# Start-up reordering around the first mix: the aggregated-bias split moved to the Vector engine, with up-weight splits, expert folding and warm-up matmuls rescheduled

A Trainium2 kernel in raw Bass, reviewed for correctness before it was run.

## The reference

~~~python
import numpy as np
import jax
import jax.numpy as jnp
def _softmax(x, axis=-1):
    return jax.nn.softmax(x, axis=axis)
def _gelu(x):
    return jax.nn.gelu(x, approximate=True)
def _silu(x):
    return jax.nn.silu(x)
def _sigmoid(x):
    return jax.nn.sigmoid(x)
def _layernorm(x, axis=-1, eps=1e-05):
    m = jnp.mean(x, axis=axis, keepdims=True)
    v = jnp.var(x, axis=axis, keepdims=True)
    return (x - m) / jnp.sqrt(v + eps)
def _scatter_add(tgt, idx, src, axis=0):
    return tgt.at[idx].add(src)
def _segment_sum(src, seg, n):
    return jax.ops.segment_sum(src, seg, n)
kernel_name = 'mk_adaln_ffn_d1_seqx_r8_42eab4'
def setup_inputs(seed: int=0):
    np.random.seed(seed)
    _w = jnp.asarray
    def _rec_inputs():
        import jax
        import jax.numpy as jnp
        _rk = jax.random.key(seed)
        x = -0.000125 + 0.9999 * jax.random.normal(jax.random.fold_in(_rk, 1), (64, 32, 512), jnp.float32)
        _lenS = 32 - jax.random.randint(jax.random.fold_in(_rk, 7), (64,), 0, max(1, 32 // 4) + 1, jnp.int32)
        _lenS2 = 32 - jax.random.randint(jax.random.fold_in(_rk, 8), (64,), 0, max(1, 32 // 4) + 1, jnp.int32)
        cond_128 = 0.0061147 + 1.02565 * jax.random.normal(jax.random.fold_in(_rk, 11), (64, 128), jnp.float32)
        return (x, cond_128)
    x, cond_128 = _rec_inputs()
    def _L0_cond_setup():
        import jax, jax.numpy as jnp
        import numpy as np
        K = 8
        T = 1.0
        D_EMBD = 128
        IN_C = 32
        OUT_C = 32
        BS = 32
        H = 512
        HID = 128
        key = jax.random.key(seed)
        ks = jax.random.split(key, 10)
        s = lambda fan_in: 1.0 / np.sqrt(fan_in)
        return {'x': jax.random.normal(ks[0], (BS, IN_C, H), dtype=jnp.float32), 'embedding': jax.random.normal(ks[1], (BS, D_EMBD), dtype=jnp.float32), 'W0': jax.random.normal(ks[2], (D_EMBD, HID), dtype=jnp.float32) * s(D_EMBD), 'b0': jnp.zeros((HID,), dtype=jnp.float32), 'W1': jax.random.normal(ks[3], (HID, HID), dtype=jnp.float32) * s(HID), 'b1': jnp.zeros((HID,), dtype=jnp.float32), 'W2': jax.random.normal(ks[4], (HID, K), dtype=jnp.float32) * s(HID), 'b2': jnp.zeros((K,), dtype=jnp.float32), 'weight': jax.random.normal(ks[5], (K, OUT_C, IN_C, 1), dtype=jnp.float32) * s(IN_C), 'bias_k': jax.random.normal(ks[6], (K, OUT_C), dtype=jnp.float32) * 0.1}
    _L0_cond_all = _L0_cond_setup()
    _L0_cond_in = {k: v for k, v in _L0_cond_all.items() if k in ('W0', 'b0', 'W1', 'b1', 'W2', 'b2', 'weight', 'bias_k')}
    del _L0_cond_all
    def _L0_ffn_setup():
        import jax, jax.numpy as jnp
        import numpy as np
        HID, INT, LAT, NE, K = (512, 1024, 256, 8, 2)
        LN_EPS = 1e-05
        def _layernorm(x, gamma, beta):
            mu = jnp.mean(x, axis=-1, keepdims=True)
            var = jnp.var(x, axis=-1, keepdims=True)
            return (x - mu) * jax.lax.rsqrt(var + LN_EPS) * gamma + beta
        key = jax.random.key(seed)
        ks = jax.random.split(key, 8)
        s = lambda d: 1.0 / np.sqrt(d)
        return {'hidden_states': jax.random.normal(ks[0], (4, 256, HID), jnp.float32), 'gate_w': jax.random.normal(ks[1], (HID, NE), jnp.float32) * s(HID), 'up_w': jax.random.normal(ks[2], (HID, INT), jnp.float32) * s(HID), 'down_w': jax.random.normal(ks[3], (INT, HID), jnp.float32) * s(INT), 'fc1_w': jax.random.normal(ks[4], (HID, LAT), jnp.float32) * s(HID), 'fc2_w': jax.random.normal(ks[5], (LAT, HID), jnp.float32) * s(LAT), 'expert_w': jax.random.normal(ks[6], (LAT, LAT), jnp.float32), 'ln_gamma': jnp.ones((HID,), jnp.float32), 'ln_beta': jnp.zeros((HID,), jnp.float32)}
    _L0_ffn_all = _L0_ffn_setup()
    _L0_ffn_in = {k: v for k, v in _L0_ffn_all.items() if k in ('gate_w', 'up_w', 'down_w', 'fc1_w', 'fc2_w', 'expert_w', 'ln_gamma', 'ln_beta')}
    del _L0_ffn_all
    return {'x': x, 'cond_128': cond_128, 'L0_cond_W0': _L0_cond_in['W0'], 'L0_cond_b0': _L0_cond_in['b0'], 'L0_cond_W1': _L0_cond_in['W1'], 'L0_cond_b1': _L0_cond_in['b1'], 'L0_cond_W2': _L0_cond_in['W2'], 'L0_cond_b2': _L0_cond_in['b2'], 'L0_cond_weight': _L0_cond_in['weight'], 'L0_cond_bias_k': _L0_cond_in['bias_k'], 'L0_ffn_gate_w': _L0_ffn_in['gate_w'], 'L0_ffn_up_w': _L0_ffn_in['up_w'], 'L0_ffn_down_w': _L0_ffn_in['down_w'], 'L0_ffn_fc1_w': _L0_ffn_in['fc1_w'], 'L0_ffn_fc2_w': _L0_ffn_in['fc2_w'], 'L0_ffn_expert_w': _L0_ffn_in['expert_w'], 'L0_ffn_ln_gamma': _L0_ffn_in['ln_gamma'], 'L0_ffn_ln_beta': _L0_ffn_in['ln_beta']}
def reference(x, cond_128, L0_cond_W0, L0_cond_b0, L0_cond_W1, L0_cond_b1, L0_cond_W2, L0_cond_b2, L0_cond_weight, L0_cond_bias_k, L0_ffn_gate_w, L0_ffn_up_w, L0_ffn_down_w, L0_ffn_fc1_w, L0_ffn_fc2_w, L0_ffn_expert_w, L0_ffn_ln_gamma, L0_ffn_ln_beta):
    import jax
    import jax.numpy as jnp
    def _L0_cond_ref(x, embedding, W0, b0, W1, b1, W2, b2, weight, bias_k):
        import jax, jax.numpy as jnp
        import numpy as np
        K = 8
        T = 1.0
        D_EMBD = 128
        IN_C = 32
        OUT_C = 32
        BS = 32
        H = 512
        HID = 128
        h = jax.nn.gelu(embedding @ W0 + b0, approximate=False)
        h = jax.nn.gelu(h @ W1 + b1, approximate=False)
        att = jax.nn.softmax((h @ W2 + b2) / T, axis=-1)
        agg_w = jnp.einsum('bk,koi->boi', att, weight[..., 0])
        agg_b = att @ bias_k
        out = jnp.einsum('boi,bih->boh', agg_w, x) + agg_b[:, :, None]
        return out
    def _L0_ffn_ref(hidden_states, gate_w, up_w, down_w, fc1_w, fc2_w, expert_w, ln_gamma, ln_beta):
        import jax, jax.numpy as jnp
        import numpy as np
        HID, INT, LAT, NE, K = (512, 1024, 256, 8, 2)
        LN_EPS = 1e-05
        def _layernorm(x, gamma, beta):
            mu = jnp.mean(x, axis=-1, keepdims=True)
            var = jnp.var(x, axis=-1, keepdims=True)
            return (x - mu) * jax.lax.rsqrt(var + LN_EPS) * gamma + beta
        logits = jnp.einsum('bsh,he->bse', hidden_states, gate_w)
        routing_weights, selected_experts = jax.lax.top_k(logits, K)
        h = jax.nn.relu(jnp.einsum('bsh,hi->bsi', hidden_states, up_w)) ** 2
        shared_out = jnp.einsum('bsi,ih->bsh', h, down_w)
        x_latent = jnp.einsum('bsh,hl->bsl', hidden_states, fc1_w)
        expert_out = jnp.einsum('bsl,lm->bsm', x_latent, expert_w)
        moe_out = expert_out * jnp.sum(routing_weights, axis=-1, keepdims=True)
        routed_out = jnp.einsum('bsl,lh->bsh', moe_out, fc2_w)
        return _layernorm(shared_out + routed_out, ln_gamma, ln_beta)
    x = x + _L0_ffn_ref(_L0_cond_ref(x, cond_128, L0_cond_W0, L0_cond_b0, L0_cond_W1, L0_cond_b1, L0_cond_W2, L0_cond_b2, L0_cond_weight, L0_cond_bias_k), L0_ffn_gate_w, L0_ffn_up_w, L0_ffn_down_w, L0_ffn_fc1_w, L0_ffn_fc2_w, L0_ffn_expert_w, L0_ffn_ln_gamma, L0_ffn_ln_beta)
    return x
_drawn_inputs = setup_inputs
def setup_inputs(seed=0):
    import zlib
    import numpy as np
    out = dict(_drawn_inputs(seed))
    spreads = {'L0_cond_b0': (0.0, 0.1),
     'L0_cond_b1': (0.0, 0.1),
     'L0_cond_b2': (0.0, 0.1),
     'L0_ffn_ln_gamma': (1.0, 0.2),
     'L0_ffn_ln_beta': (0.0, 0.1)}
    factors = {}
    for name, (base, spread) in spreads.items():
        noise = np.random.default_rng([zlib.crc32(name.encode()), seed]).standard_normal(out[name].shape)
        drawn = base * np.exp(spread * noise) if base else spread * noise
        out[name] = jnp.asarray(drawn.astype(out[name].dtype))
    for name, factor in factors.items():
        out[name] = (out[name] * factor).astype(out[name].dtype)
    return out
~~~

## The kernel before

This version passed the check below.

Parts that the change does not touch are left out, as marked.

~~~python
import concourse.bass as bass
from concourse import mybir
from contextlib import ExitStack
def adaln_ffn_kernel(
    nc: bass.Bass,
    x: bass.AP,
    mlp: bass.AP,
    kernels: bass.AP,
    latents: bass.AP,
    experts: bass.AP,
    up_w: bass.AP,
    down_w: bass.AP,
    affine: bass.AP,
    out: bass.AP,
):
    fp32 = mybir.dt.float32
    f32r = mybir.dt.float32r
    ALU = mybir.AluOpType
    ACT = mybir.ActivationFunctionType
    AX = mybir.AxisListType
    NB, C, HID = x.shape
    D = mlp.shape[0]
    K = mlp.shape[1] - NB - 2 * D - 2
    GR = kernels.shape[0] // 3
    INT = up_w.shape[1]
    LAT = experts.shape[0]
    NE = latents.shape[1] - LAT
    P = 128
    G = P // C
    NT = NB // G
    TB = 4
    TOK = TB * P
    NBLK = NT // TB
    HC, IC, LC = HID // P, INT // P, LAT // P
    EPS = 1e-5
    ONE_BITS = 0x3F800000
    GC = 96
    WB = 4
    UPC = INT // 4
    DNC = IC // 4
    UP_BANK = [m % WB for m in range(IC)]
    LAT_BANK = [0, 1]
    GATE_BANK = 2
    MIX_BANK = [3, 0, 2, 3]
    MIX0_BANK = [7, 4, 7, 4]
    TOP_BANK = 1
# ... lines 47 to 52 left out
    aggb_dram = nc.dram_tensor("aggb_dram", (NB * C,), fp32).ap()
    ctx = ExitStack()
    with ctx:
        def sb(name, shape, dt=fp32):
            return ctx.enter_context(nc.sbuf_tensor(name, shape, dt))
        def sem(name):
            return ctx.enter_context(nc.semaphore(name))
# ... lines 60 to 64 left out
        fc1_lo = sb("fc1_lo", [P, HC, LAT], f32r)
        q_hi = sb("q_hi", [P, LC, HID], f32r)
        q_lo = sb("q_lo", [P, LC, HID], f32r)
        gate_hl = sb("gate_hl", [P, HC, GC], f32r)
        h_hi = sb("h_hi", [P, HC, TOK], f32r)
        h_lo = sb("h_lo", [P, HC, TOK], f32r)
        sq_hi = sb("sq_hi", [P, IC, TOK], f32r)
        sq_lo = sb("sq_lo", [P, IC, TOK], f32r)
        lat_hi = sb("lat_hi", [P, LC, TOK], f32r)
        lat_lo = sb("lat_lo", [P, LC, TOK], f32r)
        x_cur = sb("x_cur", [P, TB, HID])
        h_full = sb("h_full", [P, 2, TOK])
# ... lines 77 to 97 left out
        gate_raw = latents_sb[:, :, LAT:LAT + NE]
        experts_sb = sb("experts_sb", [P, LC, LAT + HID])
        expert_T = experts_sb[:, :, 0:LAT]
        fc2_raw = experts_sb[:, :, LAT:LAT + HID]
# ... lines 102 to 107 left out
        b1_sb = mlp_sb[:, NB + 2 * D + K + 1:NB + 2 * D + K + 2]
        kernels_sb = sb("kernels_sb", [3 * GR, kernels.shape[1]])
        weight_raw = kernels_sb[:, 0:C * C]
        bias_raw = kernels_sb[:, C * C:C * C + C]
# ... lines 112 to 114 left out
        att_exp = sb("att_exp", [NB, K])
        att = relu_sq[0:NB, 0, 0:3 * GR].rearrange("b (g k) -> b g k", g=3)
        att_T = relu_sq[0:2 * GR, 1, 0:NB]
        att_parts = sq_hi[0:3 * GR, C * C // TOK, 0:NB]
        weight_parts = sq_hi[0:3 * GR, 0:C * C // TOK, :].rearrange("k a n -> k (a n)")
        bias_parts = sq_lo[0:2 * GR, 0, :]
        neg_max = sb("neg_max", [NB, 1])
        exp_sum = sb("exp_sum", [NB, 1])
        exp_inv = sb("exp_inv", [NB, 1])
        att_bias = y_buf[0:2 * GR, 0, 0:TOK]
        aggb_rows = sb("aggb_rows", [NB, C])
        gate_sb = experts_sb[0:2 * NE, 0, 0:TOK]
        ident = sb("ident", [P, P])
        pick = sb("pick", [2 * NE, NE])
        ones = sq_lo[0:2 * GR, 1, 0:P]
        half = sb("half", [P, 1])
        warm = sb("warm", [P, 1])
        ps = ctx.enter_context(nc.psum_tensor("ps", [P, 8, TOK], fp32))
        H1 = ps[:, 4, 64:64 + NB]
        H2 = ps[:, 4, 128:128 + NB]
        LOGIT = ps[0:NB, 4, 192:192 + K]
        ATT_T = ps[0:3 * GR, 4, 256:256 + NB]
        IDLE = ps[0:GC, 0, 0:2 * GC]
        AGG_B = ps[:, 1, :]
        AGGB_ROWS = ps[0:NB, 3, 0:C]
        Q = [ps[:, 6, :], ps[:, 7, :]]
        AGG = ps[:, 5, :].rearrange("p (c b) -> p c b", b=NB)
# ... lines 142 to 162 left out
        zeroed = sem("zeroed")
        const_ready = sem("const_ready")
        dve_const = sem("dve_const")
        warmed = sem("warmed")
# ... lines 167 to 179 left out
        weight_lo_ready = sem("weight_lo_ready")
        attb_hi_ready = sem("attb_hi_ready")
        attb_lo_ready = sem("attb_lo_ready")
        agg_done = sem("agg_done")
        q_done = sem("q_done")
        q_hi_ready = sem("q_hi_ready")
        q_lo_ready = sem("q_lo_ready")
        attb_ready = sem("attb_ready")
        aggb_done = sem("aggb_done")
        aggb_copied = sem("aggb_copied")
# ... lines 190 to 238 left out
        def _(sp):
# ... lines 240 to 250 left out
            sp.wait_ge(rows_stored, 16)
            sp.dma_start(agg_b[:, TOK:], aggb_dram[TOK:].partition_broadcast(P)).then_inc(aggb_loaded, 16)
            sp.wait_ge(up_hi_ready, 4)
            sp.wait_ge(up_lo_ready, IC)
            for i in range(4):
                sp.dma_start(down_raw[:, i * DNC:(i + 1) * DNC, :],
                             down_v[:, i * DNC:(i + 1) * DNC, :]).then_inc(down_loaded[i], 16)
            def load_next_x(b):
                sp.wait_ge(mix_done, HC * (b + 1))
                sp.wait_ge(xbeta_ready, b + 1)
                sp.dma_start(x_cur[:, :, :], x_v[:, bass.ds((b + 1) * TB, TB), :]).then_inc(x_loaded, 16)
            def store_block(b, tiles=TB):
                for t in range(tiles):
                    sp.wait_ge(final_done, TB * b + t + 1)
                    sp.dma_start(out_v[:, bass.ds(b * TB + t, 1), :],
                                 out_buf[:, t:t + 1, :]).then_inc(stored[t], 16)
            with sp.Fori(0, NBLK - 1) as b:
                load_next_x(b)
                store_block(b)
            store_block(NBLK - 1, TB - 1)
            for half in (0, 1):
                cols = slice(half * HID // 2, (half + 1) * HID // 2)
                sp.wait_ge(final_done, NT + half)
                sp.dma_start(out_v[:, NT - 1:NT, cols], out_buf[:, TB - 1:TB, cols]).then_inc(stored[TB - 1], 16)
            for t in range(TB - 1):
                sp.wait_ge(stored[t], 16 * NBLK)
            sp.wait_ge(stored[TB - 1], 16 * (NBLK + 1))
        @block.gpsimd
        def _(pool):
            nc.gpsimd.memset(ident[:, :], 0.0).then_inc(zeroed, 1)
            nc.gpsimd.memset(pick[:, :], 0.0).then_inc(zeroed, 1)
            pool.wait_ge(zeroed, 2)
            nc.gpsimd.affine_select(out=ident[:, :], in_=ident[:, :], compare_op=ALU.not_equal, fill=1.0,
                                    base=0, pattern=[[-1, P]], channel_multiplier=1).then_inc(const_ready, 1)
            nc.gpsimd.affine_select(out=pick[:, :], in_=pick[:, :], compare_op=ALU.not_equal, fill=1.0,
                                    base=0, pattern=[[-1, NE]], channel_multiplier=1).then_inc(zeroed, 1)
            pool.wait_ge(zeroed, 3)
            nc.gpsimd.affine_select(out=pick[:, :], in_=pick[:, :], compare_op=ALU.not_equal, fill=1.0,
                                    base=-NE, pattern=[[-1, NE]], channel_multiplier=1).then_inc(const_ready, 1)
            nc.gpsimd.memset(mix[:, :, :], 0.0).then_inc(const_ready, 1)
            nc.gpsimd.memset(half[:, :], -0.5).then_inc(const_ready, 1)
            pool.wait_ge(const_ready, 4)
            pool.wait_ge(attb_hi_ready, 1)
            nc.gpsimd.tensor_tensor(bias_parts[GR:2 * GR, :], att_bias[GR:2 * GR, :],
                                    bias_parts[GR:2 * GR, :].bitcast(fp32), ALU.subtract).then_inc(attb_lo_ready, 1)
            pool.wait_ge(attb_lo_ready, 1)
            pool.wait_ge(fc1_hi_ready, 1)
            nc.gpsimd.tensor_tensor(fc1_lo[:, :, :], fc1_raw, fc1_hi[:, :, :].bitcast(fp32),
                                    ALU.subtract).then_inc(fc1_lo_ready, 1)
            pool.wait_ge(gate_hi_ready, 1)
            nc.gpsimd.tensor_tensor(gate_hl[:, :, NE:2 * NE], gate_raw, gate_hl[:, :, 0:NE].bitcast(fp32),
                                    ALU.subtract).then_inc(gate_lo_ready, 1)
            pool.wait_ge(agg_act, 2 * G)
            pool.wait_ge(agg_dve, 2 * G)
            def next_mix(b):
                pool.wait_ge(mix_done, HC * (b + 1))
                pool.wait_ge(xbeta_ready, b + 1)
                for g in range(G):
                    if g > 0:
                        pool.wait_ge(mix_ready, G * b + g)
                    r = slice(g * C, (g + 1) * C)
                    nc.gpsimd.tensor_copy(mix[r, :, r], agg[r, bass.ds((b + 1) * TB, TB), :]).then_inc(mix_ready, 1)
            def x_plus_beta(b):
                pool.wait_ge(x_loaded, 16 * (b + 1))
                wait_past(pool, final_done, TB * b)
                nc.gpsimd.tensor_tensor(x_beta, x_cur[:, :, :],
                                        beta_b.unsqueeze(1).to_broadcast([P, TB, HID]),
                                        ALU.add).then_inc(xbeta_ready, 1)
            def inverse_deviations(b):
                for t in range(TB):
                    pool.wait_ge(mv_done, 2 * (TB * b + t + 1))
                    nc.gpsimd.tensor_tensor(rstd[:, :], mv[:, 1:2], half[:, :], ALU.pow).then_inc(rstd_done, 1)
            pool.wait_ge(affine_loaded, 16)
            pool.wait_ge(down_hi_ready, 2)
            pool.wait_ge(down_lo_ready, 2)
            def pool_block(b):
                x_plus_beta(b)
                next_mix(b)
                pool.wait_ge(mix_ready, G * (b + 1))
                inverse_deviations(b)
            pool_block(0)
            with pool.Fori(1, NBLK - 1) as b:
                pool_block(b)
            x_plus_beta(NBLK - 1)
            inverse_deviations(NBLK - 1)
        @block.scalar
        def _(act):
            act.wait_ge(dve_const, 1)
            nc.scalar.activation(warm[:, :], warm[:, :], ACT.Gelu).then_inc(warmed, 1)
            act.wait_ge(mlp_loaded, 16)
            act.wait_ge(h1_done, 1)
            nc.scalar.activation(hid1[:, :], H1, ACT.Gelu, bias=b0_sb).then_inc(gelu_done, 1)
            act.wait_ge(h2_done, 1)
            nc.scalar.activation(hid2[:, :], H2, ACT.Gelu, bias=b1_sb).then_inc(gelu_done, 1)
            act.wait_ge(warmed, 1)
            nc.scalar.activation(warm[:, :], warm[:, :], ACT.Exp).then_inc(warmed, 1)
            act.wait_ge(logit_done, 1)
            act.wait_ge(max_done, 1)
            nc.scalar.activation(att_exp[:, :], LOGIT, ACT.Exp, bias=neg_max[:, :],
                                 accum_out=exp_sum[:, :]).then_inc(exp_done, 1)
            def split_up(i):
                cols = slice(i * UPC, (i + 1) * UPC)
                act.wait_ge(up_loaded[i], 16)
                nc.scalar.copy(up_hi[:, :, cols], up_raw[:, :, cols]).then_inc(up_hi_ready, 1)
            def q_high(lc):
                act.wait_ge(q_done, lc + 1)
                nc.scalar.copy(q_hi[:, lc, :], Q[lc]).then_inc(q_hi_ready, 1)
            def mix_high(b, chunks=range(HC)):
                for c in chunks:
                    act.wait_ge(h_ready, HC * b + c + 1)
                    nc.scalar.copy(h_hi[:, c, :], h_full[:, c % 2, :]).then_inc(h_hi_ready, 1)
            act.wait_ge(attb_ready, 1)
            nc.scalar.copy(bias_parts, att_bias).then_inc(attb_hi_ready, 1)
            act.wait_ge(const_ready, 3)
            act.wait_ge(agg_done, 1)
            for q in (0, 1):
                for g in range(G):
                    nc.scalar.copy(mix_part(g, q), agg_src(q, g, TB)).then_inc(mix0_act, 1)
            act.wait_ge(aggb_done, 1)
            nc.scalar.copy(agg_b[:, 0:TOK], AGG_B).then_inc(aggb_copied, 1)
            split_up(0)
            act.wait_ge(rows_done, 1)
            nc.scalar.copy(aggb_rows[:, :], AGGB_ROWS).then_inc(rows_copied, 1)
            mix_high(0, [0])
            split_up(1)
            mix_high(0, [1, 2, 3])
            split_up(2)
            split_up(3)
            for q in (0, 1):
                for g in range(G):
                    nc.scalar.copy(agg_part(g, q), agg_src(q, g, NT)).then_inc(agg_act, 1)
            act.wait_ge(latents_loaded, 16)
            nc.scalar.copy(fc1_hi[:, :, :], fc1_raw).then_inc(fc1_hi_ready, 1)
            act.wait_ge(dve_const, 2)
            nc.scalar.copy(gate_hl[:, :, 0:NE], gate_raw).then_inc(gate_hi_ready, 1)
            def relu_square(b, m):
                act.wait_ge(up_done, IC * b + m + 1)
                wait_past(act, sq_lo_ready, IC * b + max(m - 1, 0))
                nc.scalar.activation(relu_sq[:, m % 2, :], ps[:, UP_BANK[m], :], ACT.Relu).then_inc(relu_done, 1)
                act.wait_ge(relu_done, IC * b + m + 1)
                nc.scalar.activation(relu_sq[:, m % 2, :], relu_sq[:, m % 2, :], ACT.Square).then_inc(square_done, 1)
            def latent_gate(b):
                for lc in range(LC):
                    act.wait_ge(lat_done, LC * b + lc + 1)
                    nc.scalar.copy(lat_hi[:, lc, :], ps[:, LAT_BANK[lc], :]).then_inc(lat_hi_ready, 1)
                act.wait_ge(gate_done, b + 1)
                nc.scalar.copy(gate_sb, ps[0:2 * NE, GATE_BANK, :]).then_inc(gate_copied, 1)
            def scale_routed(b):
                act.wait_ge(top2_done, b + 1)
                for t in range(TB):
                    act.wait_ge(routed_done, TB * b + t + 1)
                    wait_past(act, final_done, TB * b + max(t - 1, 0))
                    nc.scalar.mul(y_buf[:, t % 2, :], routed(t), top2[:, t:t + 1]).then_inc(scaled_done, 1)
            def down_high(i):
                ks = slice(i * DNC, (i + 1) * DNC)
                act.wait_ge(down_loaded[i], 16)
                nc.scalar.copy(down_hi[:, ks, :], down_raw[:, ks, :]).then_inc(down_hi_ready, 1)
            for m in range(IC):
                relu_square(0, m)
                if m in (0, 1):
                    q_high(m)
                if m in (2, 3, 4, 5):
                    down_high(m - 2)
            latent_gate(0)
            mix_high(1)
            scale_routed(0)
            with act.Fori(1, NBLK - 1) as b:
                for m in range(IC):
                    relu_square(b, m)
                latent_gate(b)
                mix_high(b + 1)
                scale_routed(b)
            for m in range(IC):
                relu_square(NBLK - 1, m)
            latent_gate(NBLK - 1)
            scale_routed(NBLK - 1)
        @block.vector
        def _(dve):
            nc.vector.memset(warm[:, :], 0.0).then_inc(dve_const, 1)
            nc.vector.memset(gate_hl[:, :, :].bitcast(mybir.dt.uint32), 0).then_inc(dve_const, 1)
            nc.vector.memset(ones[:, :].bitcast(mybir.dt.uint32), ONE_BITS).then_inc(dve_const, 1)
            nc.vector.memset(att[:, :, :], 0.0).then_inc(dve_const, 1)
            dve.wait_ge(kernels_loaded, 16)
            nc.vector.tensor_copy(weight_parts, weight_raw).then_inc(weight_hi_ready, 1)
            dve.wait_ge(weight_hi_ready, 1)
            lo = slice(2 * GR, 3 * GR)
            nc.vector.tensor_tensor(weight_parts[lo, :], weight_raw[lo, :], weight_parts[lo, :].bitcast(fp32),
                                    ALU.subtract).then_inc(weight_lo_ready, 1)
            dve.wait_ge(logit_done, 1)
            nc.vector.tensor_reduce(neg_max[:, :], LOGIT, AX.X, ALU.max, negate=True).then_inc(max_done, 1)
            dve.wait_ge(exp_done, 1)
            nc.vector.reciprocal(exp_inv[:, :], exp_sum[:, :]).then_inc(inv_done, 1)
            dve.wait_ge(inv_done, 1)
            dve.wait_ge(dve_const, 4)
            nc.vector.tensor_scalar(att[:, :, 0:K], att_exp[:, :].unsqueeze(1).to_broadcast([NB, 3, K]),
                                    exp_inv[:, :], None, ALU.mult).then_inc(att_done, 1)
            dve.wait_ge(attT_done, 1)
            nc.vector.tensor_copy(att_parts[:, :], ATT_T).then_inc(att_hi_ready, 1)
            dve.wait_ge(att_hi_ready, 1)
            lo = slice(GR, 2 * GR)
            nc.vector.tensor_tensor(att_parts[lo, :], ATT_T[lo, :], att_parts[lo, :].bitcast(fp32),
                                    ALU.subtract).then_inc(att_lo_ready, 1)
            nc.vector.tensor_copy(att_T[:, :], ATT_T[0:2 * GR, :]).then_inc(attT_copied, 1)
            dve.wait_ge(attT_copied, 1)
            nc.vector.tensor_tensor(
                att_bias.rearrange("k (b o) -> k b o", o=C),
                att_T[:, 0:TOK // C].unsqueeze(2).to_broadcast([2 * GR, TOK // C, C]),
                bias_raw[0:2 * GR, :].unsqueeze(1).to_broadcast([2 * GR, TOK // C, C]),
                ALU.mult).then_inc(attb_ready, 1)
            def split_up(m, n=1):
                cols = slice(m * P, (m + n) * P)
                dve.wait_ge(up_hi_ready, (m + n - 1) * P // UPC + 1)
                nc.vector.tensor_tensor(up_lo[:, :, cols], up_raw[:, :, cols],
                                        up_hi[:, :, cols].bitcast(fp32), ALU.subtract).then_inc(up_lo_ready, n)
            def q_low(lc):
                dve.wait_ge(q_hi_ready, lc + 1)
                nc.vector.tensor_tensor(q_lo[:, lc, :], Q[lc], q_hi[:, lc, :].bitcast(fp32),
                                        ALU.subtract).then_inc(q_lo_ready, 1)
            def mix_bias(b, c):
                dve.wait_ge(mix_done, HC * b + c + 1)
                bank = MIX0_BANK[c] if isinstance(b, int) and b == 0 else MIX_BANK[c]
                wait_past(dve, h_hi_ready, HC * b + max(c - 1, 0))
                wait_past(dve, h_lo_ready, HC * b + max(c - 1, 0))
                nc.vector.tensor_tensor(h_full[:, c % 2, :], ps[:, bank, :],
                                        agg_b[:, bass.ds(b * TOK, TOK)], ALU.add).then_inc(h_ready, 1)
            def mix_low(b, c):
                dve.wait_ge(h_hi_ready, HC * b + c + 1)
                nc.vector.tensor_tensor(h_lo[:, c, :], h_full[:, c % 2, :], h_hi[:, c, :].bitcast(fp32),
                                        ALU.subtract).then_inc(h_lo_ready, 1)
            dve.wait_ge(const_ready, 3)
            dve.wait_ge(agg_done, 1)
            for q in (2, 3):
                for g in range(G):
                    nc.vector.tensor_copy(mix_part(g, q), agg_src(q, g, TB)).then_inc(mix0_dve, 1)
            dve.wait_ge(aggb_copied, 1)
            mix_bias(0, 0)
            split_up(0)
            mix_low(0, 0)
            split_up(1)
            mix_bias(0, 1)
            split_up(2, 2)
            mix_low(0, 1)
            mix_bias(0, 2)
            mix_low(0, 2)
            mix_bias(0, 3)
            mix_low(0, 3)
            split_up(4, 2)
            split_up(6, 2)
            for q in (2, 3):
                for g in range(G):
                    nc.vector.tensor_copy(agg_part(g, q), agg_src(q, g, NT)).then_inc(agg_dve, 1)
            def split_square(b, m):
                dve.wait_ge(square_done, IC * b + m + 1)
                nc.vector.tensor_copy(sq_hi[:, m, :], relu_sq[:, m % 2, :]).then_inc(sq_hi_ready, 1)
                dve.wait_ge(sq_hi_ready, IC * b + m + 1)
                nc.vector.tensor_tensor(sq_lo[:, m, :], relu_sq[:, m % 2, :], sq_hi[:, m, :].bitcast(fp32),
                                        ALU.subtract).then_inc(sq_lo_ready, 1)
            def latent_low(b):
                for lc in range(LC):
                    dve.wait_ge(lat_hi_ready, LC * b + lc + 1)
                    nc.vector.tensor_tensor(lat_lo[:, lc, :], ps[:, LAT_BANK[lc], :],
                                            lat_hi[:, lc, :].bitcast(fp32), ALU.subtract).then_inc(lat_lo_ready, 1)
            def top_two(b):
                dve.wait_ge(gate_lo_ready, 1)
                dve.wait_ge(logits_done, b + 1)
                for t in range(TB):
                    nc.vector.max(out=top8[:, t, :], in_=ps[:, TOP_BANK, t * NE:(t + 1) * NE]).then_inc(top8_done, 1)
                dve.wait_ge(top8_done, TB * (b + 1))
                nc.vector.tensor_tensor(top2[:, :], top8[:, :, 0], top8[:, :, 1], ALU.add).then_inc(top2_done, 1)
            def normalise(b, t):
                n = TB * b + t + 1
                y = y_buf[:, t % 2, :]
                dve.wait_ge(scaled_done, n)
                dve.wait_ge(shared_done, n)
                nc.vector.tensor_tensor(y, shared(t), y, ALU.add).then_inc(y_done, 1)
                dve.wait_ge(y_done, n)
                nc.vector.bn_stats(out=stats[:, :], in_=y).then_inc(stats_done, 1)
                dve.wait_ge(affine_loaded, 16)
                dve.wait_ge(stats_done, n)
                nc.vector.bn_aggr(out=mv[:, :], in_=stats[:, :]).then_inc(mv_done, 1)
                dve.wait_ge(mv_done, 2 * n - 1)
                nc.vector.tensor_scalar(mv[:, 1:2], mv[:, 1:2], EPS, None, ALU.add).then_inc(mv_done, 1)
                nc.vector.scalar_tensor_tensor(out=y, in0=y, scalar=mv[:, 0:1], in1=gamma_b,
                                               op0=ALU.subtract, op1=ALU.mult).then_inc(gamma_done, 1)
                dve.wait_ge(gamma_done, n)
                dve.wait_ge(rstd_done, n)
# ... lines 537 to 541 left out
            def normalise_last():
# ... lines 543 to 556 left out
                nc.vector.scalar_tensor_tensor(out=y, in0=y, scalar=mv[:, 0:1], in1=gamma_b,
                                               op0=ALU.subtract, op1=ALU.mult).then_inc(gamma_done, 1)
                dve.wait_ge(gamma_done, n)
                dve.wait_ge(rstd_done, n)
# ... lines 561 to 566 left out
            def down_low(i):
                ks = slice(i * DNC, (i + 1) * DNC)
                dve.wait_ge(down_hi_ready, i + 1)
                nc.vector.tensor_tensor(down_lo[:, ks, :], down_raw[:, ks, :], down_hi[:, ks, :].bitcast(fp32),
                                        ALU.subtract).then_inc(down_lo_ready, 1)
            for m in range(IC):
                split_square(0, m)
# ... lines 574 to 608 left out
            top_two(NBLK - 1)
            for t in range(TB - 1):
                normalise(NBLK - 1, t)
            normalise_last()
        @block.tensor
        def _(pe):
            def stay_warm(n):
                for i in range(n):
                    nc.tensor.matmul(IDLE, gate_hl[:, 0, :], gate_hl[:, 1:3, :], start=True, stop=True)
            def fold_expert(lc, half, m):
                cols = slice(half * HID // 2, (half + 1) * HID // 2)
                return nc.tensor.matmul(Q[lc][:, cols], expert_T[:, m, lc * P:(lc + 1) * P],
                                        fc2_raw[:, m, cols], start=(m == 0), stop=(m == LC - 1))
            pe.wait_ge(dve_const, 3)
            stay_warm(11)
            pe.wait_ge(mlp_loaded, 16)
            nc.tensor.matmul(H1, w0_sb, cond_T, start=True, stop=True).then_inc(h1_done, 1)
            stay_warm(5)
            pe.wait_ge(gelu_done, 1)
            nc.tensor.matmul(H2, w1_sb, hid1[:, :], start=True, stop=True).then_inc(h2_done, 1)
            stay_warm(4)
            pe.wait_ge(kernels_loaded, 16)
            pe.wait_ge(gelu_done, 2)
            nc.tensor.matmul(LOGIT, hid2[:, :], w2_sb, start=True, stop=False)
            nc.tensor.matmul(LOGIT, ones[0:1, 0:NB].bitcast(fp32), b2_sb, start=False, stop=True).then_inc(logit_done, 1)
            stay_warm(1)
            pe.wait_ge(experts_loaded, 16)
            fold_expert(0, 0, 0)
            stay_warm(1)
            pe.wait_ge(const_ready, 1)
            pe.wait_ge(att_done, 1)
            nc.tensor.transpose(ATT_T, att[:, :, :].rearrange("b g k -> b (g k)"), ident[0:NB, 0:NB]).then_inc(attT_done, 1)
            stay_warm(3)
            pe.wait_ge(weight_lo_ready, 1)
            pe.wait_ge(att_lo_ready, 1)
            for c in range(C // G):
                last = nc.tensor.matmul(AGG[:, c, :], weight_parts[:, c * P:(c + 1) * P], att_parts[:, :],
                                        start=True, stop=True)
            last.then_inc(agg_done, 1)
            pe.wait_ge(attT_copied, 1)
            nc.tensor.matmul(AGGB_ROWS, att_T[0:K, :], bias_raw[0:K, :], start=True, stop=True).then_inc(rows_done, 1)
            fold_expert(0, 0, 1)
            pe.wait_ge(attb_lo_ready, 1)
            nc.tensor.matmul(AGG_B, ones[:, :], bias_parts, start=True, stop=True).then_inc(aggb_done, 1)
            def mix_chunk(b, c, bank):
                for t in range(TB):
                    last = nc.tensor.matmul(ps[:, bank, t * P:(t + 1) * P],
                                            x_cur[:, t, c * P:(c + 1) * P], mix[:, t, :], start=True, stop=True)
                last.then_inc(mix_done, 1)
            pe.wait_ge(x_loaded, 16)
            pe.wait_ge(mix0_act, 2 * G)
            pe.wait_ge(mix0_dve, 2 * G)
            mix_chunk(0, 0, MIX0_BANK[0])
            mix_chunk(0, 1, MIX0_BANK[1])
            pe.wait_ge(h_ready, 1)
            mix_chunk(0, 2, MIX0_BANK[2])
            fold_expert(0, 1, 0)
            def three_products(dst, a_hi, a_lo, b_hi, b_lo, first, last):
                nc.tensor.matmul(dst, a_hi, b_hi, start=first, stop=False)
                nc.tensor.matmul(dst, a_hi, b_lo, start=False, stop=False)
                return nc.tensor.matmul(dst, a_lo, b_hi, start=False, stop=last)
            def up_chunk(m, c):
                cols = slice(m * P, (m + 1) * P)
                return three_products(ps[:, UP_BANK[m], :], up_hi[:, c, cols], up_lo[:, c, cols],
                                      h_hi[:, c, :], h_lo[:, c, :], c == 0, c == HC - 1)
            def up_first_block():
                for c in range(HC):
                    pe.wait_ge(h_hi_ready, c + 1)
                    pe.wait_ge(h_lo_ready, c + 1)
                    for m in range(WB):
                        if c == 0:
                            pe.wait_ge(up_lo_ready, m + 1)
                        if c == 0 and m == 3:
                            pe.wait_ge(rows_copied, 1)
                        last = up_chunk(m, c)
                        if c == HC - 1:
                            last.then_inc(up_done, 1)
                    if c == 0:
                        pe.wait_ge(h_ready, 2)
                        mix_chunk(0, 3, MIX0_BANK[3])
                        fold_expert(0, 1, 1).then_inc(q_done, 1)
                pe.wait_ge(h_ready, 3)
                for half in (0, 1):
                    for m in range(LC):
                        last = fold_expert(1, half, m)
                last.then_inc(q_done, 1)
                for m in range(WB, IC):
                    pe.wait_ge(up_lo_ready, m + 1)
                    pe.wait_ge(relu_done, m - WB + 1)
                    for c in range(HC):
                        last = up_chunk(m, c)
                    last.then_inc(up_done, 1)
            def up_product(b):
                for m in range(IC):
                    if m == 1:
                        pe.wait_ge(top2_done, b)
                    if m >= WB:
                        pe.wait_ge(relu_done, IC * b + m - WB + 1)
                    for c in range(HC):
                        if m == 0:
                            pe.wait_ge(h_hi_ready, HC * b + c + 1)
                            pe.wait_ge(h_lo_ready, HC * b + c + 1)
                        last = up_chunk(m, c)
                    last.then_inc(up_done, 1)
            def latent_product(b):
                for lc in range(LC):
                    cols = slice(lc * P, (lc + 1) * P)
                    pe.wait_ge(relu_done, IC * b + WB + lc + 1)
                    for c in range(HC):
                        last = three_products(ps[:, LAT_BANK[lc], :], fc1_hi[:, c, cols], fc1_lo[:, c, cols],
                                              h_hi[:, c, :], h_lo[:, c, :], c == 0, c == HC - 1)
                    last.then_inc(lat_done, 1)
            def gate_product(b):
                pe.wait_ge(relu_done, IC * b + WB + LC + 1)
                for c in range(HC):
                    nc.tensor.matmul(ps[0:GC, GATE_BANK, :], gate_hl[:, c, :], h_hi[:, c, :],
                                     start=(c == 0), stop=False)
                    last = nc.tensor.matmul(ps[0:GC, GATE_BANK, :], gate_hl[:, c, :], h_lo[:, c, :],
                                            start=False, stop=(c == HC - 1))
                last.then_inc(gate_done, 1)
            def logits_to_rows(b):
                pe.wait_ge(lat_lo_ready, LC * b + 2)
                pe.wait_ge(gate_copied, b + 1)
                for t in range(TB):
                    last = nc.tensor.matmul(ps[:, TOP_BANK, t * NE:(t + 1) * NE],
                                            gate_sb[:, t * P:(t + 1) * P], pick[:, :],
                                            start=True, stop=True)
                last.then_inc(logits_done, 1)
            def down_product(b, first_block=False, last_block=False):
                for t in range(TB):
                    rows = slice(t * P, (t + 1) * P)
                    wait_past(pe, y_done, TB * b + max(t - 1, 0))
                    for lc in range(LC):
                        if t == 0:
                            pe.wait_ge(lat_hi_ready, LC * b + lc + 1)
                            pe.wait_ge(lat_lo_ready, LC * b + lc + 1)
                        last = three_products(routed(t), lat_hi[:, lc, rows], lat_lo[:, lc, rows],
                                              q_hi[:, lc, :], q_lo[:, lc, :], lc == 0, lc == LC - 1)
                    last.then_inc(routed_done, 1)
                    if last_block and t == 0:
                        logits_to_rows(b)
# ... lines 750 to 752 left out
                    if last_block and t == TB - 1:
                        for half in (0, 1):
                            cols = slice(half * HID // 2, (half + 1) * HID // 2)
                            for m in range(IC):
                                last = three_products(last_shared(half), sq_hi[:, m, rows], sq_lo[:, m, rows],
                                                      down_hi[:, m, cols], down_lo[:, m, cols],
                                                      m == 0, m == IC - 1)
                            last.then_inc(shared_done, 1)
                        continue
                    for m in range(IC):
                        if t == 0:
                            if first_block and m % DNC == 0:
                                pe.wait_ge(down_lo_ready, m // DNC + 1)
                            pe.wait_ge(sq_lo_ready, IC * b + m + 1)
                        last = three_products(shared(t), sq_hi[:, m, rows], sq_lo[:, m, rows],
                                              down_hi[:, m, :], down_lo[:, m, :], m == 0, m == IC - 1)
                    last.then_inc(shared_done, 1)
            def block_of(b, first_block=False, last_block=False):
                if first_block:
# ... lines 772 to 779 left out
                if not last_block:
# ... lines 781 to 783 left out
                    mix_chunk(b + 1, 0, MIX_BANK[0])
                    pe.wait_ge(lat_lo_ready, LC * b + 1)
                    mix_chunk(b + 1, 1, MIX_BANK[1])
                    logits_to_rows(b)
# ... lines 788 to 795 left out
_OUTS = [((64, 32, 512), 'float32')]
def kernel(x, cond_128, L0_cond_W0, L0_cond_b0, L0_cond_W1, L0_cond_b1, L0_cond_W2, L0_cond_b2, L0_cond_weight,
# ... lines 798 to 824 left out
    for name, value in ins.items():
        v = _np.ascontiguousarray(value)
        arrays[f"in_{name}_dram"] = v
        args.append(nc.dram_tensor(f"in_{name}_dram", v.shape, _mybir.dt.from_np(v.dtype), kind="ExternalInput").ap())
    for i, (shape, dtype) in enumerate(_OUTS):
        dt = _mybir.dt.from_np(_np.dtype(dtype))
        args.append(nc.dram_tensor(f"out_{i}_dram", shape, dt, kind="ExternalOutput").ap())
# ... lines 832 to 836 left out
~~~

## The change

The change shortens the path to the first up-projection. The high/low split of the attention-weighted bias now runs entirely on the Vector engine, right after the product that feeds it, so it no longer hops through ScalarE and GpSimd. The up-weight splits move earlier on both ScalarE and VectorE, filling time spent waiting for the broadcast bias. On TensorE the expert-folding matmuls move off the critical path, and three idle matmuls keep the array warm before the first mix.

~~~diff
--- before.py
+++ after.py
@@ -288,13 +288,8 @@
             nc.gpsimd.affine_select(out=pick[:, :], in_=pick[:, :], compare_op=ALU.not_equal, fill=1.0,
                                     base=-NE, pattern=[[-1, NE]], channel_multiplier=1).then_inc(const_ready, 1)
             nc.gpsimd.memset(mix[:, :, :], 0.0).then_inc(const_ready, 1)
             nc.gpsimd.memset(half[:, :], -0.5).then_inc(const_ready, 1)
-            pool.wait_ge(const_ready, 4)
-            pool.wait_ge(attb_hi_ready, 1)
-            nc.gpsimd.tensor_tensor(bias_parts[GR:2 * GR, :], att_bias[GR:2 * GR, :],
-                                    bias_parts[GR:2 * GR, :].bitcast(fp32), ALU.subtract).then_inc(attb_lo_ready, 1)
-            pool.wait_ge(attb_lo_ready, 1)
             pool.wait_ge(fc1_hi_ready, 1)
             nc.gpsimd.tensor_tensor(fc1_lo[:, :, :], fc1_raw, fc1_hi[:, :, :].bitcast(fp32),
                                     ALU.subtract).then_inc(fc1_lo_ready, 1)
             pool.wait_ge(gate_hi_ready, 1)
@@ -358,22 +353,20 @@
             def mix_high(b, chunks=range(HC)):
                 for c in chunks:
                     act.wait_ge(h_ready, HC * b + c + 1)
                     nc.scalar.copy(h_hi[:, c, :], h_full[:, c % 2, :]).then_inc(h_hi_ready, 1)
-            act.wait_ge(attb_ready, 1)
-            nc.scalar.copy(bias_parts, att_bias).then_inc(attb_hi_ready, 1)
             act.wait_ge(const_ready, 3)
             act.wait_ge(agg_done, 1)
             for q in (0, 1):
                 for g in range(G):
                     nc.scalar.copy(mix_part(g, q), agg_src(q, g, TB)).then_inc(mix0_act, 1)
+            split_up(0)
             act.wait_ge(aggb_done, 1)
             nc.scalar.copy(agg_b[:, 0:TOK], AGG_B).then_inc(aggb_copied, 1)
-            split_up(0)
             act.wait_ge(rows_done, 1)
             nc.scalar.copy(aggb_rows[:, :], AGGB_ROWS).then_inc(rows_copied, 1)
+            split_up(1)
             mix_high(0, [0])
-            split_up(1)
             mix_high(0, [1, 2, 3])
             split_up(2)
             split_up(3)
             for q in (0, 1):
@@ -456,8 +449,13 @@
                 att_bias.rearrange("k (b o) -> k b o", o=C),
                 att_T[:, 0:TOK // C].unsqueeze(2).to_broadcast([2 * GR, TOK // C, C]),
                 bias_raw[0:2 * GR, :].unsqueeze(1).to_broadcast([2 * GR, TOK // C, C]),
                 ALU.mult).then_inc(attb_ready, 1)
+            dve.wait_ge(attb_ready, 1)
+            nc.vector.tensor_copy(bias_parts, att_bias).then_inc(attb_hi_ready, 1)
+            dve.wait_ge(attb_hi_ready, 1)
+            nc.vector.tensor_tensor(bias_parts[lo, :], att_bias[lo, :], bias_parts[lo, :].bitcast(fp32),
+                                    ALU.subtract).then_inc(attb_lo_ready, 1)
             def split_up(m, n=1):
                 cols = slice(m * P, (m + n) * P)
                 dve.wait_ge(up_hi_ready, (m + n - 1) * P // UPC + 1)
                 nc.vector.tensor_tensor(up_lo[:, :, cols], up_raw[:, :, cols],
@@ -481,15 +479,15 @@
             dve.wait_ge(agg_done, 1)
             for q in (2, 3):
                 for g in range(G):
                     nc.vector.tensor_copy(mix_part(g, q), agg_src(q, g, TB)).then_inc(mix0_dve, 1)
+            split_up(0, 2)
             dve.wait_ge(aggb_copied, 1)
             mix_bias(0, 0)
-            split_up(0)
+            split_up(2)
             mix_low(0, 0)
-            split_up(1)
             mix_bias(0, 1)
-            split_up(2, 2)
+            split_up(3)
             mix_low(0, 1)
             mix_bias(0, 2)
             mix_low(0, 2)
             mix_bias(0, 3)
@@ -646,11 +644,11 @@
                                         start=True, stop=True)
             last.then_inc(agg_done, 1)
             pe.wait_ge(attT_copied, 1)
             nc.tensor.matmul(AGGB_ROWS, att_T[0:K, :], bias_raw[0:K, :], start=True, stop=True).then_inc(rows_done, 1)
-            fold_expert(0, 0, 1)
             pe.wait_ge(attb_lo_ready, 1)
             nc.tensor.matmul(AGG_B, ones[:, :], bias_parts, start=True, stop=True).then_inc(aggb_done, 1)
+            stay_warm(3)
             def mix_chunk(b, c, bank):
                 for t in range(TB):
                     last = nc.tensor.matmul(ps[:, bank, t * P:(t + 1) * P],
                                             x_cur[:, t, c * P:(c + 1) * P], mix[:, t, :], start=True, stop=True)
@@ -661,9 +659,9 @@
             mix_chunk(0, 0, MIX0_BANK[0])
             mix_chunk(0, 1, MIX0_BANK[1])
             pe.wait_ge(h_ready, 1)
             mix_chunk(0, 2, MIX0_BANK[2])
-            fold_expert(0, 1, 0)
+            fold_expert(0, 0, 1)
             def three_products(dst, a_hi, a_lo, b_hi, b_lo, first, last):
                 nc.tensor.matmul(dst, a_hi, b_hi, start=first, stop=False)
                 nc.tensor.matmul(dst, a_hi, b_lo, start=False, stop=False)
                 return nc.tensor.matmul(dst, a_lo, b_hi, start=False, stop=last)
@@ -685,9 +683,11 @@
                             last.then_inc(up_done, 1)
                     if c == 0:
                         pe.wait_ge(h_ready, 2)
                         mix_chunk(0, 3, MIX0_BANK[3])
-                        fold_expert(0, 1, 1).then_inc(q_done, 1)
+                for m in range(LC):
+                    last = fold_expert(0, 1, m)
+                last.then_inc(q_done, 1)
                 pe.wait_ge(h_ready, 3)
                 for half in (0, 1):
                     for m in range(LC):
                         last = fold_expert(1, half, m)
~~~

## The check

The check is the build for the chip, then a run in the instruction-level simulator with its race detector on. The run must end, and the outputs must be finite and agree with the reference within bounds. The ways it can end:

A. it passes
B. a data race: two accesses to the same memory (SBUF, PSUM or DRAM) that nothing orders, a PSUM bank conflict among them
C. a semaphore race: a wait that different increments can meet, or an increment or clear that is not ordered with a wait and can change what the wait sees
D. deadlock or hang: instructions wait on each other for ever, whether the build finds the cycle, the simulator stops, or the run times out
E. NaN or inf turns up in an output or on the way
F. wrong values: finite, but they differ from the reference by more than the check allows
G. a read of memory that was never written or still holds another tile's data, or an access out of bounds
H. the build refuses the kernel: no space, an operand or instruction that the hardware rules do not allow, or a check of the builder such as low-precision accumulation
I. the chip stops the program with an error

## The review, before the run

Sizes: NB=64, C=32, HID=512, so G=4, TB=4, TOK=512, NBLK=4, HC=4, IC=8, LC=2, UPC=256. GR is taken as 32 from the quadrant slicing.

**Bias split on VectorE.** `lo` still holds `slice(GR, 2 * GR)`, its second assignment. The copy waits for `attb_ready`, and the subtract waits for `attb_hi_ready`. PE waits for `attb_lo_ready` before `AGG_B`. Both SBUF inputs start on the same partition. Copy-to-f32r then subtract is the form already used for `weight_parts`.

**Reuse of that storage.** `bias_parts` and `ones` live in `sq_lo`, `att_bias` in `y_buf`, and `att_T` in `relu_sq`. ACT no longer waits for `attb_ready`, but it still waits for `aggb_done`, which follows `attb_lo_ready`. It also waits for `rows_done`. Its later writes to `relu_sq` and `y_buf` are therefore ordered. DVE reaches `split_square` after `aggb_copied`, so `sq_lo` is safe.

**up_lo_ready counts.** The increments are 2+1+1+2+2 = 8 = IC. The `up_hi_ready` thresholds are:
- `split_up(0, 2)`: 128//256+1 = 1
- `split_up(2)`: 2
- `split_up(3)`: 384//256+1 = 2
- `split_up(4, 2)`: 3
- `split_up(6, 2)`: 4

Each covers the columns it reads. PE's `up_lo_ready, m + 1` for m=0..3 gets 2, 2, 3, 4 in column order.

**Cycles.** DVE's `split_up(0, 2)` needs only ACT's `split_up(0)`, which now precedes the `aggb_done` wait. `aggb_done` needs DVE work issued earlier. `mix_bias(0, 0)` needs `aggb_copied` and the first mix. `split_up(2)` needs ACT's `split_up(1)`, which comes before ACT's `h_ready` wait. PE at c=0, m=3 needs DVE's `split_up(3)`, which sits behind `mix_bias(0, 1)`; its `mix_done` 2 was issued before the up matmuls. `mix_bias(0, 3)` needs the mix issued after c=0, as before. The SP load order is left out, but ACT's weight splits keep their order relative to `rows_copied`. No cycle appears.

**Expert folding.** `fold_expert(0, 0, 1)` continues the group opened by `fold_expert(0, 0, 0)` in bank 6. Between them PE uses banks 0, 1, 3, 4, 5 and 7, so no start flag clears bank 6. Half 1 starts after half 0 is complete. `q_done` still gets two increments in order. Bank 7 folding still waits for `h_ready` 3.

**New stay_warm(3).** It writes bank 0, which nobody else reads yet, and reads `gate_hl`. ACT later overwrites `gate_hl`. These reads come after `aggb_done`, so that semaphore does not cover them. However, ACT first passes `h_ready`, which follows `mix_done`, a later PE increment. PE completes in order, so the overwrite is ordered.

**Other banks.** `AGG_B` in bank 1 is copied before `h_ready`, hence before `up_chunk(1)`. Bank 3 is guarded by `rows_copied`. Bank 4 is guarded by `attT_copied` before the second mix.

**Least trusted place: GpSimd constants.** The deleted `pool.wait_ge(const_ready, 4)` was the only visible wait for `memset(half)`, which GpSimd later reads in the `ALU.pow` instruction. `mix` remains covered, because ACT and DVE wait for `const_ready` 3 and Pool waits for `agg_act` and `agg_dve`.

For `half`, Pool first waits for its own later increments: `xbeta_ready` 1, then `mix_ready` 4. If an engine's completions are in order, those imply that the memset finished. The earlier passing version already relied on ordered Pool increments, since `const_ready` 3 out of 4 had to mean the first three. Each Q7 core also reads only partitions it wrote itself, so the cross-core hazard in the Trainium skill's GPSIMD Engine Reference does not arise. A detector that credits only the named instruction with each increment would still report a race.

**Numerics.** The same products and splits are formed; only their engine and order change.

Chances: A 79%, B 12%, C 2%, D 3%, E 0.5%, F 2%, G 0.5%, H 0.5%, I 0.5%.

Forecast: A

## The result

The version passed the check.

## Which parts matter

Each of these was run through the same check:

- the change without its part at lines 292 to 296 (from `pool.wait_ge(const_ready, 4)`) of the kernel before: failed with a data race ("RaceCondition: Single-core race (core 0) / READ(sq_lo) without proper synchronization with prior op WRITE(sq_lo) which is DVE instruction #15, but this READ is only synchronized with DVE instructions through #14. / Prior Instruction I-612 : DVE TensorTensor wait:S[attb_hi_ready]>=1 out=[dt.float32r@sq_lo_set+131072:[[4096, 32], [1, 512]]] in=[dt.float32@y_buf_set+32768:[[1024, 32], [1, 512]], dt.float32@sq_lo_set+131072:[[4096, 32], [1, 512]]] op=AluOpType.subtract  update:S[attb_lo_ready]++1")
- the change without its part at lines 362 to 363 (from `act.wait_ge(attb_ready, 1)`) of the kernel before: failed with a data race ("RaceCondition: Single-core race (core 0) / WRITE(sq_lo) without proper synchronization with prior op WRITE(sq_lo) which is DVE instruction #14, but this WRITE is only synchronized with DVE instructions through #13. / Prior Instruction I-608 : DVE TensorCopy wait:S[attb_ready]>=1 out=[dt.float32r@sq_lo_set:[[4096, 64], [1, 512]]] in=[dt.float32@y_buf_set:[[1024, 64], [1, 512]]]  update:S[attb_hi_ready]++1")
- the change without its part at lines 369 to 460 (from `act.wait_ge(aggb_done, 1)`) of the kernel before: deadlocked ("DeadlockException: Deadlock detected! / simulate(): machine quiescent with 27 timeline(s) still parked — deadlock: /   core 0 I-1170: parked on DeviceAcquire { device: Engine { engine: PE, component: WAIT_STAGE }, role: OTHER, parts: DeviceParts { mask: 65535, mode: 0 } }")

## Why

**One owner for the bias split.** The split of `att_bias` into `bias_parts` now has a single writing engine. VectorE copies after `dve.wait_ge(attb_ready, 1)` and subtracts after `dve.wait_ge(attb_hi_ready, 1)`. TensorE reads after `pe.wait_ge(attb_lo_ready, 1)`.

Three runs decide this part:
- Leaving the GpSimd block in place gave a data race on `sq_lo`: a second reader and writer ran beside VectorE's subtract, DVE instruction #15.
- Leaving ScalarE's copy in place gave a write-write race on `sq_lo` with VectorE's `TensorCopy`, DVE instruction #14.
- Leaving out the part at lines 369 to 460, which holds the ScalarE reorder and the new VectorE block, deadlocked. In that version no code shown increments `attb_lo_ready`. TensorE waits for it before the `AGG_B` matmul, so `aggb_done` never comes. The message names only a parked PE instruction; the semaphore is read from the code.

The move had to be complete: keeping an old owner races, and losing the new one starves TensorE.

**Operand range.** `lo` in the new lines is the second assignment, `slice(GR, 2 * GR)`. The tool text confirms it: 32 partitions starting at `sq_lo_set+131072`, which is 32 rows of 4096. The first `lo`, `slice(2 * GR, 3 * GR)`, would lie beyond the 64 partitions of `att_bias`.

**Storage used again.** `bias_parts` and `ones` lie in `sq_lo`. In the code shown, VectorE writes `sq_lo` again only in `split_square`, after `dve.wait_ge(aggb_copied, 1)`, and that follows the matmul reading both. ScalarE no longer waits for `attb_ready`, but it still waits for `aggb_done` and `rows_done` before it touches `relu_sq` or `y_buf`.

**The dropped wait for `half`.** `pool.wait_ge(const_ready, 4)` is gone, yet the `ALU.pow` instructions read `half`. GpSimd first passes `pool.wait_ge(xbeta_ready, b + 1)`, met by a GpSimd instruction issued after the memset. The first race message says "synchronized with DVE instructions through #14", so the detector appears to credit a whole prefix of an engine's instructions. That text is about VectorE; the pass agrees with the same rule for GpSimd.

**Up-weight splits.** TensorE at `c == 0`, `m == 3` needs `up_lo_ready` 4. VectorE supplies 2 + 1 + 1 by `split_up(3)`, placed after `mix_bias(0, 1)` and before `mix_bias(0, 3)`. Putting `split_up(3)` after `mix_bias(0, 3)` would close a cycle: TensorE would wait there before issuing `mix_chunk(0, 3, ...)`, whose `mix_done` VectorE would be waiting for (not run).

**Expert folding in bank 6.** Half 0 finishes with `fold_expert(0, 0, 1)` before half 1 opens. The Trainium skill's page "PSUM — Partial Sum Buffer" says a group's first-matmul flag clears the written bits of the whole bank on the quadrants that the matmul writes, here all four. Had `fold_expert(0, 1, 0)` stayed ahead of the moved `fold_expert(0, 0, 1)`, on the chip the latter would have overwritten half 0's first product instead of adding to it (not run).

**Warm-up matmuls.** `stay_warm(3)` reads `gate_hl`, which ScalarE later overwrites. ScalarE first passes `h_ready`, which follows `mix_done` from a TensorE instruction issued after these matmuls.

**Not settled.** No run shown isolates the ScalarE or VectorE split order, the dropped wait for `half`, the fold moves or `stay_warm(3)`. Whether the change is faster is not shown either.

## On a chip

The pass does not show that the three extra idle matmuls and the shorter chain save time. The Trainium skill's page "TensorE: Matmul & The Clock Gate" describes a free-running activity window whose phase varies from run to run, so the gain has to be measured. That VectorE's conversion to float32r rounds on silicon as ScalarE's did rests on nothing shown.

## The review in hindsight

The forecast was right. The deciding step was the chain in "Bias split on VectorE" together with "Reuse of that storage": it named all three waits, checked which `lo` was in force, and saw that ScalarE's lost `attb_ready` wait is covered by `aggb_done`. The runs with parts left out bear on this chain, and the tool text confirms the guessed GR of 32.

The cycle and fold paragraphs also hold against the code.

One doubt stayed open: "A detector that credits only the named instruction with each increment would still report a race." The review gave B 12%. The review's own argument, that the kernel before already relied on ordered GpSimd increments, spoke against it. The first race message's wording, "through #14", points the same way.

## What to carry to other kernels

When a step moves to another engine, check that every old owner is gone and that the new owner increments every semaphore the old ones did. Here each half-done version failed: two with a data race, one with a deadlock. When a wait is deleted along with the moved step, list everything else it covered and check which remaining wait still orders each. When accumulating matmuls are reordered within a PSUM bank, finish one group before the next start flag, since that flag clears the whole bank's written bits on every quadrant its matmul writes.
